# A change to a kernel

A Trainium2 kernel in raw Bass. Each change is traced through the code before it is run; then its result is given, and at the end why.

## The inputs

From the reference program:

~~~python
kernel_name = 'mk_metaformer_d1_conv_nchw512_r4_29a44b'
_drawn_inputs = setup_inputs
def setup_inputs(seed: int=0):
    np.random.seed(seed)
    _w = jnp.asarray
    def _rec_inputs():
        import jax
        import jax.numpy as jnp
        _gk = jax.random.key(seed)
        x = -0.0003482 + 1 * jax.random.normal(jax.random.fold_in(_gk, 1), (4, 128, 24, 24), jnp.float32)
        return x
    x = _rec_inputs()
    def _L0_conv_setup():
        import jax, jax.numpy as jnp
        import numpy as np
        HEADS = 8
        DIM = 128
        SCALE = (DIM // HEADS) ** (-0.5)
        key = jax.random.key(seed)
        k1, k2, k3, k4 = jax.random.split(key, 4)
        B, C, H, W = (4, DIM, 24, 24)
        x = jax.random.normal(k1, (B, C, H, W), dtype=jnp.float32)
        w_qkv = jax.random.normal(k2, (3 * DIM, DIM), dtype=jnp.float32) * DIM ** (-0.5)
        w_out = jax.random.normal(k3, (DIM, DIM), dtype=jnp.float32) * DIM ** (-0.5)
        b_out = jax.random.normal(k4, (DIM,), dtype=jnp.float32) * 0.01
        return {'x': x, 'w_qkv': w_qkv, 'w_out': w_out, 'b_out': b_out}
    _L0_conv_all = _L0_conv_setup()
    _L0_conv_in = {k: v for k, v in _L0_conv_all.items() if k in ('w_qkv', 'w_out', 'b_out')}
    del _L0_conv_all
    def _L0_ffn_setup():
        import jax, jax.numpy as jnp
        import numpy as np
        K = 2
        key = jax.random.key(seed)
        k1, k2, k3, k4 = jax.random.split(key, 4)
        B, L, D, H, E = (8, 256, 128, 256, 16)
        x = jax.random.normal(k1, (B, L, D), dtype=jnp.float32)
        W_gate = jax.random.normal(k2, (D, E), dtype=jnp.float32) * 0.02
        W1 = jax.random.normal(k3, (E, D, H), dtype=jnp.float32) * 0.02
        W2 = jax.random.normal(k4, (E, H, D), dtype=jnp.float32) * 0.02
        return {'x': x, 'W_gate': W_gate, 'W1': W1, 'W2': W2}
    _L0_ffn_all = _L0_ffn_setup()
    _L0_ffn_in = {k: v for k, v in _L0_ffn_all.items() if k in ('W_gate', 'W1', 'W2')}
    del _L0_ffn_all
    return {'x': x, 'L0_conv_w_qkv': _L0_conv_in['w_qkv'], 'L0_conv_w_out': _L0_conv_in['w_out'], 'L0_conv_b_out': _L0_conv_in['b_out'], 'L0_ffn_W_gate': _L0_ffn_in['W_gate'], 'L0_ffn_W1': _L0_ffn_in['W1'], 'L0_ffn_W2': _L0_ffn_in['W2']}
def setup_inputs(seed=0):
    import zlib
    import numpy as np
    out = dict(_drawn_inputs(seed))
    spreads = {}
    factors = {'L0_conv_b_out': 5.786, 'L0_ffn_W_gate': 8.0, 'L0_ffn_W1': 8.0, 'L0_ffn_W2': 8.0}
    for name, (base, spread) in spreads.items():
        noise = np.random.default_rng([zlib.crc32(name.encode()), seed]).standard_normal(out[name].shape)
        drawn = base * np.exp(spread * noise) if base else spread * noise
        out[name] = jnp.asarray(drawn.astype(out[name].dtype))
    for name, factor in factors.items():
        out[name] = (out[name] * factor).astype(out[name].dtype)
    return out
~~~

## The kernel

This version passes the check below.

~~~python
from contextlib import ExitStack
import numpy as np
import concourse.bass as bass
from concourse import mybir
F32 = mybir.dt.float32
BF16 = mybir.dt.bfloat16
I32 = mybir.dt.int32
U32 = mybir.dt.uint32
ALU = mybir.AluOpType
ACT = mybir.ActivationFunctionType
AX = mybir.AxisListType
P = 128
B, C, H, W = 4, 128, 24, 24
HEADS = 8
HD = C // HEADS
SCALE = HD ** -0.5
E = 16
HID = 256
NHALF = HID // P
EPS_C = 1e-6
EPS_T = 1e-5
TOK = B * H * W
RG = 4
WP = 32
GT = RG * W
NG = 3
CT = NG * GT
CR = NG * RG
NCH = TOK // CT
HF = 2
HQ = HEADS // HF
NP = HEADS // 2
TOPK = 2
TS = 128
CAP = TOK + TS
RW = C + 4
ID, GATE = C, C + 1
NT = (TOPK * TOK + E * (TS - 1)) // TS + 1
XB = 8
WB = 4
HEAD = NT % XB
LOOPS = NT // XB - 1
YROWS = TOPK * TOK
WARM = 40
IN_RANGE = "clamped where the tile table is worked out"
SKIP = 8192
def build(nc, x, w_qkv, w_out, b_out, w_gate, w1, w2, out):
    x_v = x.rearrange("b c h w -> c b (h w)")
    out_v = out.rearrange("b c h w -> c b (h w)")
    slots = nc.dram_tensor("slots", (E * CAP, RW), F32, kind="Internal").ap()
    y_rows = nc.dram_tensor("y_rows", (YROWS, C), F32, kind="Internal").ap()
    ctx = ExitStack()
    with ctx:
        def sb(name, shape, dt=F32):
            return ctx.enter_context(nc.sbuf_tensor(name, shape, dt))
        def sem(name):
            return ctx.enter_context(nc.semaphore(name))
        x_sb = sb("x_sb", [P, TOK])
        t_sb = sb("t_sb", [P, TOK])
        wqkv_sb = sb("wqkv_sb", [P, 3, C])
        wout_sb = sb("wout_sb", [P, C])
        wT = sb("wT", [P, 4, C])
        bo = sb("bo", [P, 1])
        wg = sb("wg", [P, E])
        w_sb = sb("w_sb", [P, E, HID + NHALF * C])
        id_wg = sb("id_wg", [P, P + E])
        ident, wgc = id_wg[:, 0:P], id_wg[:, P:]
        cmat = sb("cmat", [P, P])
        avg = sb("avg", [P, P])
        tri = sb("tri", [GT, GT], BF16)
        ones = sb("ones", [GT, P], BF16)
        hmask = sb("hmask", [P, HEADS])
        kmask = sb("kmask", [P, HQ])
        hscale = sb("hscale", [P, HF, HQ])
        pmask = sb("pmask", [P, 2])
        iota_e = sb("iota_e", [P, E])
        ebase = sb("ebase", [P, E])
        ids = sb("ids", [GT, TOPK, NG])
        chunk_step = sb("chunk_step", [GT, TOPK, NG])
        zero_c = sb("zero_c", [P, 1])
        eps_c = sb("eps_c", [P, 1])
        eps_t = sb("eps_t", [P, 1])
        lnv = sb("lnv", [P, CT])
        lnv2 = sb("lnv2", [GT, NG])
        zeros = sb("zeros", [P, 512], BF16)
        pad_rows = sb("pad_rows", [P, RW])
        padid = sb("padid", [P, 1])
        sq = [sb(f"sq{i}", [P, CT]) for i in range(2)]
        rstd = sb("rstd", [P, CT])
        xn = [sb(f"xn{i}", [P, CR * WP]) for i in range(2)]
        qs = [sb(f"qs{i}", [P, CR * WP]) for i in range(2)]
        km = [sb(f"km{i}", [P, HQ, CT]) for i in range(2)]
        vs = [sb(f"vs{i}", [P, NG * C]) for i in range(2)]
        mx = sb("mx", [P, HF * NG * HQ])
        den = sb("den", [P, HF * NG * HQ])
        rden = sb("rden", [P, HF * NG * HQ])
        es = [sb(f"es{i}", [P, HF * NG * HQ, W]) for i in range(2)]
        ex = [sb(f"ex{i}", [P, HF * NG * HQ, WP]) for i in range(2)]
        exT = [sb(f"exT{i}", [P, HF * NG * HQ, WP]) for i in range(2)]
        av0 = sb("av0", [P, CT])
        o_sb = [sb(f"o_sb{i}", [P, CT]) for i in range(2)]
        tc = [sb(f"tc{i}", [P, CT]) for i in range(2)]
        bst = sb("bst", [GT, NG, 6])
        bmv = sb("bmv", [GT, NG, 2])
        nmr = sb("nmr", [GT, NG])
        rstd2 = sb("rstd2", [GT, NG])
        rows = [sb(f"rows{i}", [GT, TOPK, NG, RW]) for i in range(2)]
        lg = sb("lg", [GT, NG, E])
        m8 = sb("m8", [GT, NG, 8])
        i8 = sb("i8", [GT, NG, 8], U32)
        idx = sb("idx", [GT, TOPK, NG])
        nm0 = sb("nm0", [GT, NG])
        dm = sb("dm", [GT, NG])
        junk = sb("junk", [GT, NG, E])
        tl_sb = sb("tl_sb", [GT, NG * (C + E)])
        esum = sb("esum", [GT, NG])
        e2 = sb("e2", [GT, NG])
        oh = sb("oh", [GT, TOPK, NG * E])
        mt = sb("mt", [GT, NG, E], BF16)
        msum = sb("msum", [GT, E])
        macc = sb("macc", [GT, E])
        maccb = sb("maccb", [GT, E], BF16)
        posb = sb("posb", [GT, NG * E])
        prod = sb("prod", [GT, TOPK, NG * E])
        destf = sb("destf", [GT, TOPK * NG])
        dest = [sb(f"dest{i}", [GT, TOPK * NG], U32) for i in range(2)]
        rg = sb("rg", [GT, NG])
        iota_t = sb("iota_t", [P, NT])
        iota_p = sb("iota_p", [P, 1])
        cnt = sb("cnt", [P, E])
        nt_i = sb("nt_i", [P, E], I32)
        nt_f = sb("nt_f", [P, E])
        ct_f = sb("ct_f", [P, E])
        one_e = sb("one_e", [P, E])
        past = sb("past", [P, NT, E + 1])
        tw = sb("tw", [P, NT, E])
        first = sb("first", [P, NT])
        c_t = sb("c_t", [P, NT])
        e_t = sb("e_t", [P, NT])
        j128 = sb("j128", [P, NT])
        start = sb("start", [P, NT])
        skip = sb("skip", [P, NT])
        e_c = sb("e_c", [P, NT])
        rowoff = sb("rowoff", [P, NT], I32)
        woff = sb("woff", [P, NT], I32)
        we = [sb(f"we{i}", [P, HID + NHALF * C]) for i in range(WB)]
        xs = [sb(f"xs{i}", [P, RW]) for i in range(XB)]
        xT = [sb(f"xT{i}", [P, TS]) for i in range(2)]
        hT = [sb(f"hT{i}", [P, NHALF, TS]) for i in range(2)]
        y_sb = [sb(f"y_sb{i}", [P, C]) for i in range(XB)]
        ret = [sb(f"ret{i}", [P, 1], U32) for i in range(XB)]
        gate = [sb(f"gate{i}", [P, 1]) for i in range(XB)]
        NY = TOK // P
        FB = 4
        YB = [(m, min(m + FB, NY)) for m in range(0, NY, FB)]
        yk = sb("yk", [P, TOPK, NY * C])
        ysum = sb("ysum", [P, NY * C])
        fin = x_sb
        ps = ctx.enter_context(nc.psum_tensor("ps", [P, 8 * 512], F32))
        def bank(i, n=512, p=P):
            return ps[0:p, i * 512:i * 512 + n]
        XC_Q, VAR_K, S0, AV0, V_B, PJ_B, TR_B, POS_B = 0, 1, 2, 4, 4, 5, 6, 7
        TL = ps[0:GT, TR_B * 512:TR_B * 512 + NG * (C + E)]
        POS = ps[0:GT, POS_B * 512:POS_B * 512 + NG * E]
        CNT = ps[0:P, POS_B * 512 + 64:POS_B * 512 + 64 + E]
        s_view = ps[:, S0 * 512:(S0 + 2) * 512].rearrange("p (f n) -> p f n", f=HF)[:, :, 0:NG * HQ * W] \
            .rearrange("p f (a j) -> p f a j", j=W)
        av_view = ps[:, AV0 * 512:(AV0 + 4) * 512].rearrange("p (r n) -> p r n", r=RG)[:, :, 0:2 * NG * W] \
            .rearrange("p r (a n) -> p r a n", a=2)
        s_cst = sem("s_cst")
        s_cstv = sem("s_cstv")
        s_free = sem("s_free")
        s_carrier = sem("s_carrier")
        s_masks = sem("s_masks")
        s_xin = [sem(f"s_xin{i}") for i in range(2)]
        s_win = sem("s_win")
        s_wl = sem("s_wl")
        s_pre = sem("s_pre")
        s_wtp = sem("s_wtp")
        s_wt = sem("s_wt")
        s_v = sem("s_v")
        s_xc = sem("s_xc")
        s_sq = sem("s_sq")
        s_var = sem("s_var")
        s_xn = sem("s_xn")
        s_qp = sem("s_qp")
        s_kp = sem("s_kp")
        s_q = sem("s_q")
        s_km = sem("s_km")
        s_vp = sem("s_vp")
        s_vs = sem("s_vs")
        s_s = sem("s_s")
        s_sub = sem("s_sub")
        s_e = sem("s_e")
        s_et = sem("s_et")
        s_av = sem("s_av")
        s_av0 = sem("s_av0")
        s_o = sem("s_o")
        s_pj = sem("s_pj")
        s_t = sem("s_t")
        s_tcp = sem("s_tcp")
        s_lg = sem("s_lg")
        s_tl = sem("s_tl")
        s_st = sem("s_st")
        s_rows = sem("s_rows")
        s_rows2 = sem("s_rows2")
        s_m0 = sem("s_m0")
        s_mt = sem("s_mt")
        s_gx = sem("s_gx")
        s_pos = sem("s_pos")
        s_pb = sem("s_pb")
        s_macc = sem("s_macc")
        s_meta = sem("s_meta")
        s_scat = [sem(f"s_scat{i}") for i in range(2)]
        s_cnt = sem("s_cnt")
        s_tab = sem("s_tab")
        s_ld = [sem(f"s_ld{i}") for i in range(XB)]
        s_trx = sem("s_trx")
        s_xT = sem("s_xT")
        s_h = sem("s_h")
        s_g = sem("s_g")
        s_we = sem("s_we")
        s_yp = sem("s_yp")
        s_y = sem("s_y")
        s_ret = sem("s_ret")
        s_ysc = [sem(f"s_ysc{i}") for i in range(XB)]
        s_yk = [sem(f"s_yk{i}") for i in range(len(YB))]
        s_ys = sem("s_ys")
        s_yt = sem("s_yt")
        s_fin = sem("s_fin")
        s_out = sem("s_out")
        s_rs, s_mx, s_den, s_rden, s_nrm, s_bst, s_bmv, s_rs2, s_lgs, s_m8, s_i8, s_idx, s_oh, s_ms, s_ma, \
            s_pr, s_df, s_rg, s_ids, s_lnv, s_lnv2 = [sem(f"s_{k}") for k in (
                "rs", "mx", "den", "rden", "nrm", "bst", "bmv", "rs2", "lgs", "m8", "i8", "idx", "oh", "ms",
                "ma", "pr", "df", "rg", "ids", "lnv", "lnv2")]
        NCST = 12
        CREDIT = 1
        TPI = 2
        def has(k):
            return not isinstance(k, int) or 0 <= k < NCH
        def steps(eng, step):
            step(0, 0)
            with eng.Fori(0, (NCH - 4) // 2) as i:
                for j in (1, 2):
                    step(i * 2 + j, j % 2)
            for n in range(NCH - 3, NCH):
                step(n, n % 2)
        def tiles(eng, step, last=NT):
            for j in range(HEAD):
                step(0, j)
            with eng.Fori(0, LOOPS) as i:
                for j in range(HEAD, HEAD + XB):
                    step(i, j)
            for t in range(HEAD + LOOPS * XB, last):
                step(0, t)
        def used(i, j):
            return i * 16 + 16 * (j // XB + 1)
        block = ctx.enter_context(nc.Block())
        @block.sync
        def _(sp):
            sp.dma_start(wqkv_sb[:, :, :], w_qkv.rearrange("(a o) c -> o a c", a=3)).then_inc(s_win, 16)
            sp.dma_start(x_sb[:, 0:TOK // B], x_v[:, 0, :]).then_inc(s_xin[0], 16)
            sp.dma_start(wout_sb[:, :], w_out).then_inc(s_win, 16)
            sp.dma_start(bo[:, :], b_out.rearrange("(c a) -> c a", a=1)).then_inc(s_win, 16)
            sp.dma_start(wg[:, :], w_gate).then_inc(s_win, 16)
            sp.dma_start(x_sb[:, TOK // B:].rearrange("c (b n) -> c b n", b=B - 1),
                         x_v[:, 1:, :]).then_inc(s_xin[1], 16)
            sp.wait_ge(s_cstv, 2)
            sp.dma_start(slots.rearrange("(e p) w -> p e w", e=E)[0:TS, :, :],
                         pad_rows[:, :].unsqueeze(1).broadcast_to([P, E, RW])).then_inc(s_pre, 16)
            sp.sem_inc(s_free, TPI)
            with sp.Fori(0, NCH // TPI) as i:
                for c in range(TPI):
                    sp.wait_ge(s_scat[c], i * (16 * TOPK * NG) + 16 * TOPK * NG)
                    sp.sem_inc(s_free, 1)
            sp.wait_ge(s_tab, 1)
            sp.wait_ge(s_pre, 16)
            sp.wait_ge(s_scat[0], 16 * TOPK * NG * NCH // 2)
            sp.wait_ge(s_scat[1], 16 * TOPK * NG * NCH // 2)
            def load(off, i, j):
                sp.dma_start(xs[j % XB][:, :], slots[bass.DynSlice(off, TS), :]).then_inc(s_ld[j % XB], 16)
            def offsets(t, n):
                return nc.values_load_multi_w_load_instructions(
                    rowoff[0:1, bass.ds(t, n)], engines=(sp.engine,), min_val=0, max_val=E * CAP - TS,
                    skip_runtime_bounds_check_because=IN_RANGE)[1]
            for j0 in range(0, XB, 4):
                for j, off in enumerate(offsets(j0, 4)):
                    load(off, 0, j0 + j)
            def reload(i, j, off):
                t = i * XB + j
                sp.wait_ge(s_trx, t + 1)
                sp.wait_ge(s_ret, t + 1)
                load(off, i, j)
            for j, off in enumerate(offsets(XB, HEAD)):
                reload(0, j, off)
            with sp.Fori(0, LOOPS) as i:
                for j0 in range(HEAD, HEAD + XB, 4):
                    for j, off in enumerate(offsets(i * XB + j0 + XB, 4)):
                        reload(i, j0 + j, off)
            for b in range(XB):
                sp.wait_ge(s_ysc[b], 16 * len(range(b, NT, XB)))
            y_v = y_rows.rearrange("(k n p) d -> p k n d", k=TOPK, p=P)
            for b, (n0, n1) in enumerate(YB):
                for k in range(TOPK):
                    sp.dma_start(yk[:, k, n0 * C:n1 * C].rearrange("p (n d) -> p n d", d=C),
                                 y_v[:, k, n0:n1, :]).then_inc(s_yk[b], 16)
            for b in range(B):
                sp.wait_ge(s_fin, -(-(b + 1) * (TOK // B) // (FB * P)))
                sp.dma_start(out_v[:, b, :], fin[:, b * (TOK // B):(b + 1) * (TOK // B)]).then_inc(s_out, 16)
            sp.wait_ge(s_out, 16 * B)
        @block.gpsimd
        def _(pool):
            g = nc.gpsimd
            for free in (s_ids, s_tcp):
                pool.sem_inc(free, CREDIT)
            g.memset(chunk_step[:, :, :], float(CT))
            g.memset(ident[:, :], 0.0).then_inc(s_cst, 1)
            g.memset(tri[:, :], 0.0).then_inc(s_cst, 1)
            g.memset(hmask[:, :], 1.0).then_inc(s_cst, 1)
            pool.wait_ge(s_cst, 3)
            g.affine_select(out=ident[:, :], in_=ident[:, :], compare_op=ALU.not_equal, fill=1.0,
                            base=0, pattern=[[-1, P]], channel_multiplier=1).then_inc(s_cst, 1)
            g.affine_select(out=tri[:, :], in_=tri[:, :], compare_op=ALU.is_ge, fill=1.0,
                            base=0, pattern=[[-1, GT]], channel_multiplier=1).then_inc(s_cst, 1)
            g.affine_select(out=hmask[:, :], in_=hmask[:, :], compare_op=ALU.is_ge, fill=0.0,
                            base=0, pattern=[[-HD, HEADS]], channel_multiplier=1).then_inc(s_cst, 1)
            pool.wait_ge(s_cst, 6)
            g.affine_select(out=hmask[:, :], in_=hmask[:, :], compare_op=ALU.is_ge, fill=0.0,
                            base=HD - 1, pattern=[[HD, HEADS]], channel_multiplier=-1).then_inc(s_cst, 1)
            exact = dict(allow_small_or_imprecise_dtypes=True)
            g.iota(iota_e[:, :], pattern=[[1, E]], base=0, channel_multiplier=0, **exact).then_inc(s_cst, 1)
            g.iota(ebase[:, :], pattern=[[CAP, E]], base=0, channel_multiplier=0, **exact).then_inc(s_cst, 1)
            g.iota(ids[:, :, :], pattern=[[TOK, TOPK], [GT, NG]], base=0, channel_multiplier=1,
                   **exact).then_inc(s_cst, 1)
            g.iota(iota_t[:, :], pattern=[[1, NT]], base=0, channel_multiplier=0, **exact).then_inc(s_cst, 1)
            g.iota(iota_p[:, :], pattern=[[0, 1]], base=0, channel_multiplier=1, **exact).then_inc(s_cst, 1)
            pool.wait_ge(s_pre, 16)
            def step(n, c):
                if has(n):
                    pool.wait_ge(s_t, n + 1)
                    pool.sem_inc(s_carrier, 1)
                    g.tensor_copy(t_sb[:, bass.ds(n * CT, CT)], tc[c][:, :]).then_inc(s_tcp, 1)
                m, o = n - 1, 1 - c
                if has(m):
                    pool.wait_ge(s_rows, m + 1)
                    pool.sem_inc(s_carrier, 1)
                    g.tensor_copy(rows[o][:, 1, :, 0:C], rows[o][:, 0, :, 0:C]).then_inc(s_rows2, 1)
                    pool.wait_ge(s_rows2, m + 1)
                    pool.wait_ge(s_meta, m + 1)
                    g.tensor_tensor(ids[:, :, :], ids[:, :, :], chunk_step[:, :, :], ALU.add).then_inc(s_ids, 1)
                    for k in range(TOPK):
                        for gr in range(NG):
                            g.indirect_dma_start(
                                out=slots[:, :],
                                out_offset=bass.IndirectOffsetOnAxis(
                                    ap=dest[o][:, k * NG + gr:k * NG + gr + 1], axis=0),
                                in_=rows[o][:, k, gr, :], in_offset=None).then_inc(s_scat[o], 16)
            steps(pool, step)
            step(NCH, NCH % 2)
            def scatter_outputs(i, j):
                b = j % XB
                pool.wait_ge(s_y, i * XB + j + 1)
                pool.sem_inc(s_carrier, 1)
                g.indirect_dma_start(
                    out=y_rows[:, :], out_offset=bass.IndirectOffsetOnAxis(ap=ret[b][:, 0:1], axis=0),
                    in_=y_sb[b][:, :], in_offset=None,
                    bounds_check=YROWS - 1, oob_is_err=False).then_inc(s_ysc[b], 16)
            tiles(pool, scatter_outputs)
        @block.scalar
        def _(act):
            a = nc.scalar
            act.dma_start(w_sb[:, :, 0:HID], w1.rearrange("e d h -> d e h")).then_inc(s_wl, 16)
            for f in range(NHALF):
                act.dma_start(w_sb[:, :, HID + f * C:HID + (f + 1) * C],
                              w2[:, f * P:(f + 1) * P, :].rearrange("e p d -> p e d")).then_inc(s_wl, 16)
            act.preload_act_table_set("natural_log_exp_and_others")
            act.wait_ge(s_cst, NCST)
            act.wait_ge(s_wtp, 1)
            a.activation(wT[:, :, :], bank(1).rearrange("p (a c) -> p a c", a=4), ACT.Copy).then_inc(s_wt, 1)
            act.wait_ge(s_wtp, 2)
            a.activation(wgc[:, :], bank(0, E), ACT.Copy).then_inc(s_wt, 1)
            def squares(k, c):
                act.wait_ge(s_xc, k + 1)
                a.activation(sq[c][:, :], bank(XC_Q, CT), ACT.Square).then_inc(s_sq, 1)
            def channel_rstd(k):
                act.wait_ge(s_var, k + 1)
                if not isinstance(k, int) or k > 0:
                    act.wait_ge(s_xn, k)
                a.activation(lnv[:, :], bank(VAR_K, CT), ACT.Ln, bias=eps_c[:, 0:1]).then_inc(s_lnv, 1)
                act.wait_ge(s_lnv, k + 1)
                a.activation(rstd[:, :], lnv[:, :], ACT.Exp, scale=-0.5).then_inc(s_rs, 1)
            def queries(k, c):
                act.wait_ge(s_qp, k + 1)
                a.activation(qs[c][:, :].rearrange("p (a w) -> p a w", w=WP)[:, :, 0:W],
                             bank(XC_Q, CT).rearrange("p (a w) -> p a w", w=W), ACT.Copy).then_inc(s_q, 1)
            def masked_keys(k, c):
                act.wait_ge(s_kp, k + 1)
                for hq in range(HQ):
                    last = a.activation(km[c][:, hq, :], bank(VAR_K, CT), ACT.Identity,
                                        bias=zero_c[:, 0:1], scale=kmask[:, hq:hq + 1])
                last.then_inc(s_km, 1)
            def values(k, c):
                act.wait_ge(s_vp, k + 1)
                a.activation(vs[c][:, :], bank(V_B, NG * C), ACT.Copy).then_inc(s_vs, 1)
            def exps(k, c):
                act.wait_ge(s_sub, k + 1)
                a.activation(ex[c][:, :, 0:W], es[c][:, :, :], ACT.Exp).then_inc(s_e, 1)
            def first_heads(n, c):
                act.wait_ge(s_av, n + 1)
                a.activation(av0[:, :].rearrange("p (r n) -> p r n", r=RG), av_view[:, :, 0, :], ACT.Identity,
                             bias=zero_c[:, 0:1], scale=pmask[:, 0:1]).then_inc(s_av0, 1)
            def token_rows(n):
                act.wait_ge(s_lg, n + 1)
                a.activation(tl_sb[:, :], TL, ACT.Copy).then_inc(s_tl, 1)
            def token_rstd(m):
                act.wait_ge(s_bmv, m + 1)
                a.activation(lnv2[:, :], bmv[:, :, 1], ACT.Ln, bias=eps_t[0:GT, 0:1]).then_inc(s_lnv2, 1)
                act.wait_ge(s_lnv2, m + 1)
                a.activation(rstd2[:, :], lnv2[:, :], ACT.Exp, scale=-0.5).then_inc(s_rs2, 1)
            def normed_rows(m, c):
                act.wait_ge(s_st, m + 1)
                act.wait_ge(s_free, m + 1)
                for gr in range(NG):
                    last = a.activation(rows[c][:, 0, gr, 0:C], tl_sb[:, gr * (C + E):gr * (C + E) + C],
                                        ACT.Identity, bias=nmr[:, gr:gr + 1], scale=rstd2[:, gr:gr + 1])
                last.then_inc(s_rows, 1)
            def gate_exps(m):
                act.wait_ge(s_m0, m + 1)
                for gr in range(NG):
                    a.activation(junk[:, gr, :], lg[:, gr, :], ACT.Exp, bias=nm0[:, gr:gr + 1],
                                 accum_out=esum[:, gr:gr + 1])
                a.activation(e2[:, :], dm[:, :], ACT.Exp).then_inc(s_gx, 1)
            def step(n, c):
                o = 1 - c
                if has(n - 1):
                    token_rstd(n - 1)
                    normed_rows(n - 1, o)
                if has(n + 1):
                    exps(n + 1, o)
                if has(n + 3):
                    squares(n + 3, o)
                    channel_rstd(n + 3)
                if has(n):
                    first_heads(n, c)
                if has(n - 1):
                    gate_exps(n - 1)
                if has(n + 3):
                    queries(n + 3, o)
                    masked_keys(n + 3, o)
                if has(n + 2):
                    values(n + 2, c)
                if has(n):
                    token_rows(n)
            act.wait_ge(s_cstv, 2)
            squares(0, 0)
            channel_rstd(0)
            queries(0, 0)
            masked_keys(0, 0)
            squares(1, 1)
            values(0, 0)
            channel_rstd(1)
            exps(0, 0)
            queries(1, 1)
            masked_keys(1, 1)
            values(1, 1)
            squares(2, 0)
            channel_rstd(2)
            queries(2, 0)
            masked_keys(2, 0)
            steps(act, step)
            step(NCH, NCH % 2)
            def take_xT(i, j):
                act.wait_ge(s_trx, i * XB + j + 1)
                a.activation(xT[j % 2][:, :], bank(j % 2, TS), ACT.Copy).then_inc(s_xT, 1)
            def gelu(i, j):
                act.wait_ge(s_h, i * XB + j + 1)
                a.activation(hT[j % 2][:, :, :].rearrange("p f s -> p (f s)"), bank(2 + j % 2, HID),
                             ACT.Gelu).then_inc(s_g, 1)
            def tile(i, j):
                last = isinstance(i, int)
                if not last or j + 2 < NT:
                    take_xT(i, j + 2)
                if not last or j + 1 < NT:
                    gelu(i, j + 1)
            take_xT(0, 0)
            take_xT(0, 1)
            gelu(0, 0)
            tiles(act, tile)
        @block.vector
        def _(dve):
            v = nc.vector
            for free in (s_pb, s_macc):
                dve.sem_inc(free, CREDIT)
            v.memset(zero_c[:, :], 0.0)
            v.memset(eps_c[:, :], EPS_C)
            v.memset(eps_t[:, :], EPS_T)
            v.memset(zeros[:, :], 0.0)
            v.memset(pad_rows[:, :], 0.0).then_inc(s_cstv, 1)
            dve.wait_ge(s_cstv, 1)
            v.memset(pad_rows[:, ID:ID + 1].bitcast(I32), SKIP)
            v.memset(avg[:, :], 1.0 / C)
            v.memset(ones[:, :], 1.0)
            v.memset(one_e[:, :], 1.0)
            v.memset(macc[:, :], 0.0)
            v.memset(maccb[:, :], 0.0)
            v.memset(past[:, :, 0:1], 1.0)
            for c in range(2):
                v.memset(xn[c][:, :], 0.0)
                v.memset(qs[c][:, :], 0.0)
                v.memset(ex[c][:, :, :], 0.0)
                v.memset(rows[c][:, :, :, C:], 0.0)
            dve.wait_ge(s_cst, NCST)
            for f in range(HF):
                v.tensor_scalar(hscale[:, f, :], hmask[:, f * HQ:(f + 1) * HQ], SCALE, None,
                                ALU.mult).then_inc(s_masks, 1)
            v.tensor_reduce(pmask[:, :], hmask[:, :].rearrange("c (p a) -> c a p", a=2), AX.X,
                            ALU.add).then_inc(s_masks, 1)
            dve.wait_ge(s_masks, 3)
            v.tensor_tensor(kmask[:, :], hscale[:, 0, :], hscale[:, 1, :], ALU.add)
            v.tensor_scalar(cmat[:, :], ident[:, :], -1.0 / C, None, ALU.add).then_inc(s_cstv, 1)
            def layer_norm(k, c):
                dve.wait_ge(s_rs, k + 1)
                v.tensor_tensor(xn[c][:, :].rearrange("p (a w) -> p a w", w=WP)[:, :, 0:W],
                                bank(XC_Q, CT).rearrange("p (a w) -> p a w", w=W),
                                rstd[:, :].rearrange("p (a w) -> p a w", w=W), ALU.mult).then_inc(s_xn, 1)
            NS = HF * NG * HQ
            def row_max(k, c):
                dve.wait_ge(s_s, k + 1)
                v.tensor_reduce(mx[:, :].rearrange("p (f a) -> p f a", f=HF), s_view, AX.X,
                                ALU.max).then_inc(s_mx, 1)
                dve.wait_ge(s_mx, k + 1)
                v.tensor_tensor(es[c][:, :, :].rearrange("p (f a) j -> p f a j", f=HF), s_view,
                                mx[:, :].rearrange("p (f a) -> p f a", f=HF).unsqueeze(3)
                                .broadcast_to([P, HF, NG * HQ, W]), ALU.subtract).then_inc(s_sub, 1)
            def row_sum(k, c):
                dve.wait_ge(s_e, k + 1)
                v.tensor_reduce(den[:, :], ex[c][:, :, 0:W], AX.X, ALU.add).then_inc(s_den, 1)
                dve.wait_ge(s_den, k + 1)
                v.reciprocal(rden[:, :], den[:, :]).then_inc(s_rden, 1)
            def normalise(k, c):
                dve.wait_ge(s_rden, k + 1)
                v.tensor_tensor(ex[c][:, :, 0:W], ex[c][:, :, 0:W],
                                rden[:, :].unsqueeze(2).broadcast_to([P, NS, W]), ALU.mult).then_inc(s_nrm, 1)
            def turn(k, c):
                dve.wait_ge(s_nrm, k + 1)
                v.transpose(exT[c][:, :, :].rearrange("p a w -> p (a w)"),
                            ex[c][:, :, :].rearrange("p a w -> p (a w)")).then_inc(s_et, 1)
            def attn_out(n, c):
                dve.wait_ge(s_av0, n + 1)
                v.scalar_tensor_tensor(o_sb[c][:, :].rearrange("p (r n) -> p r n", r=RG), av_view[:, :, 1, :],
                                       pmask[:, 1:2], av0[:, :].rearrange("p (r n) -> p r n", r=RG),
                                       ALU.mult, ALU.add).then_inc(s_o, 1)
            def residual(n, c):
                dve.wait_ge(s_pj, n + 1)
                if not isinstance(n, int) or n >= 2:
                    dve.wait_ge(s_tcp, n - 1 + CREDIT)
                v.scalar_tensor_tensor(tc[c][:, :], bank(PJ_B, CT), bo[:, 0:1], x_sb[:, bass.ds(n * CT, CT)],
                                       ALU.add, ALU.add).then_inc(s_t, 1)
            def token_stats(m):
                dve.wait_ge(s_tl, m + 1)
                for gr in range(NG):
                    last = v.bn_stats(bst[:, gr, :], tl_sb[:, gr * (C + E):gr * (C + E) + C])
                last.then_inc(s_bst, 1)
                dve.wait_ge(s_win, 64)
                dve.wait_ge(s_bst, m + 1)
                for gr in range(NG):
                    last = v.bn_aggr(bmv[:, gr, :], bst[:, gr, :])
                last.then_inc(s_bmv, 1)
            def mean_term(m):
                dve.wait_ge(s_bmv, m + 1)
                dve.wait_ge(s_rs2, m + 1)
                v.scalar_tensor_tensor(nmr[:, :], bmv[:, :, 0], -1.0, rstd2[:, :], ALU.mult,
                                       ALU.mult).then_inc(s_st, 1)
            def top2(m):
                v.tensor_tensor(lg[:, :, :], tl_sb[:, :].rearrange("p (g e) -> p g e", g=NG)[:, :, C:],
                                rstd2[:, :].unsqueeze(2).broadcast_to([GT, NG, E]), ALU.mult).then_inc(s_lgs, 1)
                dve.wait_ge(s_win, 64)
                dve.wait_ge(s_lgs, m + 1)
                for gr in range(NG):
                    last = v.max(m8[:, gr, :], lg[:, gr, :])
                last.then_inc(s_m8, 1)
                dve.wait_ge(s_win, 64)
                dve.wait_ge(s_m8, m + 1)
                for gr in range(NG):
                    last = v.max_index(i8[:, gr, :], m8[:, gr, :], lg[:, gr, :])
                last.then_inc(s_i8, 1)
                v.tensor_tensor(dm[:, :], m8[:, :, 1], m8[:, :, 0], ALU.subtract)
                v.tensor_scalar(nm0[:, :], m8[:, :, 0], -1.0, None, ALU.mult).then_inc(s_m0, 1)
                dve.wait_ge(s_i8, m + 1)
                v.tensor_copy(idx[:, :, :], i8[:, :, 0:TOPK].rearrange("p g k -> p k g")).then_inc(s_idx, 1)
                dve.wait_ge(s_idx, m + 1)
                v.tensor_tensor(oh[:, :, :].rearrange("p k (g e) -> p (k g) e", e=E),
                                iota_e[0:GT, :].unsqueeze(1).broadcast_to([GT, TOPK * NG, E]),
                                idx[:, :, :].rearrange("p k g -> p (k g)").unsqueeze(2)
                                .broadcast_to([GT, TOPK * NG, E]), ALU.is_equal).then_inc(s_oh, 1)
                dve.wait_ge(s_oh, m + 1)
                v.tensor_tensor(mt[:, :, :].rearrange("p g e -> p (g e)"), oh[:, 0, :], oh[:, 1, :],
                                ALU.add).then_inc(s_mt, 1)
            def slot_rows(m, c):
                dve.wait_ge(s_mt, m + 1)
                v.tensor_reduce(msum[:, :], mt[:, :, :].rearrange("p g e -> p e g"), AX.X,
                                ALU.add).then_inc(s_ms, 1)
                dve.wait_ge(s_pos, m + 1)
                v.tensor_tensor(posb[:, :].rearrange("p (g e) -> p g e", g=NG),
                                POS.rearrange("p (g e) -> p g e", g=NG),
                                ebase[0:GT, :].unsqueeze(1).broadcast_to([GT, NG, E]), ALU.add).then_inc(s_pb, 1)
                dve.wait_ge(s_ms, m + 1)
                v.tensor_tensor(macc[:, :], macc[:, :], msum[:, :], ALU.add).then_inc(s_ma, 1)
                dve.wait_ge(s_pb, m + 1 + CREDIT)
                v.tensor_tensor(prod[:, :, :], oh[:, :, :], posb[:, :].unsqueeze(1)
                                .broadcast_to([GT, TOPK, NG * E]), ALU.mult).then_inc(s_pr, 1)
                dve.wait_ge(s_ma, m + 1)
                v.tensor_copy(maccb[:, :], macc[:, :]).then_inc(s_macc, 1)
                dve.wait_ge(s_pr, m + 1)
                v.tensor_reduce(destf[:, :], prod[:, :, :].rearrange("p k (g e) -> p (k g) e", e=E), AX.X,
                                ALU.add).then_inc(s_df, 1)
                dve.wait_ge(s_gx, m + 1)
                v.reciprocal(rg[:, :], esum[:, :]).then_inc(s_rg, 1)
                dve.wait_ge(s_free, m + 1)
                dve.wait_ge(s_df, m + 1)
                v.tensor_copy(dest[c][:, :], destf[:, :])
                dve.wait_ge(s_ids, m + CREDIT)
                v.tensor_copy(rows[c][:, :, :, ID].bitcast(U32), ids[:, :, :])
                dve.wait_ge(s_rg, m + 1)
                v.tensor_copy(rows[c][:, 0, :, GATE], rg[:, :])
                v.tensor_tensor(rows[c][:, 1, :, GATE], rg[:, :], e2[:, :], ALU.mult).then_inc(s_meta, 1)
            def step(n, c):
                o = 1 - c
                if has(n - 1):
                    token_stats(n - 1)
                    mean_term(n - 1)
                if has(n + 1):
                    row_max(n + 1, o)
                    row_sum(n + 1, o)
                if has(n - 1):
                    top2(n - 1)
                if has(n + 3):
                    layer_norm(n + 3, o)
                if has(n):
                    attn_out(n, c)
                if has(n + 1):
                    normalise(n + 1, o)
                if has(n):
                    residual(n, c)
                if has(n + 1):
                    turn(n + 1, o)
                if has(n - 1):
                    slot_rows(n - 1, o)
            dve.wait_ge(s_win, 64)
            layer_norm(0, 0)
            row_max(0, 0)
            layer_norm(1, 1)
            row_sum(0, 0)
            normalise(0, 0)
            turn(0, 0)
            layer_norm(2, 0)
            steps(dve, step)
            step(NCH, NCH % 2)
            step = [0]
            def then(ins):
                step[0] += 1
                ins.then_inc(s_v, 1)
                dve.wait_ge(s_v, step[0])
            dve.wait_ge(s_cnt, 1)
            then(v.tensor_copy(cnt[:, :], CNT))
            then(v.tensor_scalar(nt_i[:, :], cnt[:, :], float(TS - 1), None, ALU.add))
            then(v.tensor_scalar(nt_i[:, :], nt_i[:, :], TS.bit_length() - 1, None, ALU.logical_shift_right))
            then(v.tensor_copy(nt_f[:, :], nt_i[:, :]))
            then(v.tensor_tensor_scan(ct_f[:, :], one_e[:, :], nt_f[:, :], 0.0, ALU.mult, ALU.add))
            shape = [P, NT, E]
            then(v.tensor_tensor(past[:, :, 1:E + 1], iota_t[:, :].unsqueeze(2).broadcast_to(shape),
                                 ct_f[:, :].unsqueeze(1).broadcast_to(shape), ALU.is_ge))
            then(v.tensor_reduce(e_t[:, :], past[:, :, 1:E + 1], AX.X, ALU.add))
            then(v.tensor_tensor(tw[:, :, :], past[:, :, 1:E + 1], nt_f[:, :].unsqueeze(1).broadcast_to(shape),
                                 ALU.mult))
            then(v.tensor_reduce(first[:, :], tw[:, :, :], AX.X, ALU.add))
            then(v.tensor_tensor(tw[:, :, :], past[:, :, 0:E], past[:, :, 1:E + 1], ALU.subtract))
            then(v.tensor_tensor(tw[:, :, :], tw[:, :, :], cnt[:, :].unsqueeze(1).broadcast_to(shape), ALU.mult))
            then(v.tensor_reduce(c_t[:, :], tw[:, :, :], AX.X, ALU.add))
            then(v.tensor_tensor(j128[:, :], iota_t[:, :], first[:, :], ALU.subtract))
            then(v.tensor_scalar(j128[:, :], j128[:, :], float(TS), None, ALU.mult))
            then(v.scalar_tensor_tensor(start[:, :], c_t[:, :], -float(TS), j128[:, :], ALU.add, ALU.min))
            then(v.tensor_scalar(start[:, :], start[:, :], 0.0, None, ALU.max))
            then(v.tensor_scalar(skip[:, :], e_t[:, :], float(E), float(TS), ALU.is_equal, ALU.mult))
            then(v.tensor_tensor(skip[:, :], skip[:, :], j128[:, :], ALU.add))
            then(v.tensor_tensor(skip[:, :], skip[:, :], start[:, :], ALU.subtract))
            then(v.tensor_scalar(skip[:, :], skip[:, :], iota_p[:, 0:1], float(SKIP), ALU.is_gt, ALU.mult))
            then(v.tensor_scalar(e_c[:, :], e_t[:, :], float(E - 1), None, ALU.min))
            v.tensor_scalar(woff[:, :], e_c[:, :], float(HID + NHALF * C), None, ALU.mult)
            v.scalar_tensor_tensor(rowoff[:, :], e_c[:, :], float(CAP), start[:, :], ALU.mult,
                                   ALU.add).then_inc(s_tab, 1)
            dve.wait_ge(s_tab, 1)
            def ahead(off, i, j):
                b = j % XB
                dve.wait_ge(s_ld[b], used(i, j))
                if j >= XB:
                    dve.wait_ge(s_ysc[b], used(i, j - XB))
                elif not isinstance(i, int):
                    dve.wait_ge(s_ysc[b], i * 16)
                v.tensor_copy(gate[b][:, :], xs[b][:, GATE:GATE + 1])
                v.tensor_tensor(ret[b][:, :], xs[b][:, ID:ID + 1].bitcast(U32), skip[:, bass.ds(i * XB + j, 1)],
                                ALU.add).then_inc(s_ret, 1)
                v.tensor_copy(we[j % WB][:, :], w_flat[:, bass.ds(off, HID + NHALF * C)]).then_inc(s_we, 1)
            def expert_offsets(t, n):
                return nc.values_load_multi_w_load_instructions(
                    woff[0:1, bass.ds(t, n)], engines=(dve.engine,), min_val=0,
                    max_val=(E - 1) * (HID + NHALF * C), skip_runtime_bounds_check_because=IN_RANGE)[1]
            def tile(i, j, off):
                b = j % XB
                if off is not None:
                    ahead(off, i, j + 2)
                dve.wait_ge(s_yp, i * XB + j + 1)
                v.tensor_scalar(y_sb[b][:, :], bank(6 + j % 2, C), gate[b][:, :], None,
                                ALU.mult).then_inc(s_y, 1)
            dve.wait_ge(s_wl, 16 * (1 + NHALF))
            w_flat = w_sb[:, :, :].rearrange("p e n -> p (e n)")
            offs = expert_offsets(0, HEAD + 2)
            ahead(offs[0], 0, 0)
            ahead(offs[1], 0, 1)
            for j in range(HEAD):
                tile(0, j, offs[j + 2])
            with dve.Fori(0, LOOPS) as i:
                for j0 in range(HEAD, HEAD + XB, 4):
                    for j, off in enumerate(expert_offsets(i * XB + j0 + 2, 4)):
                        tile(i, j0 + j, off)
            t0 = HEAD + LOOPS * XB
            for j0 in range(t0, NT, 4):
                offs = expert_offsets(j0 + 2, min(4, NT - j0 - 2))
                for j in range(4):
                    tile(0, j0 + j, offs[j] if j < len(offs) else None)
            for b, (n0, n1) in enumerate(YB):
                dve.wait_ge(s_yk[b], 16 * TOPK)
                v.tensor_tensor(ysum[:, n0 * C:n1 * C], yk[:, 0, n0 * C:n1 * C], yk[:, 1, n0 * C:n1 * C],
                                ALU.add).then_inc(s_ys, 1)
            for b, (n0, n1) in enumerate(YB):
                dve.wait_ge(s_yt, b + 1)
                v.tensor_tensor(fin[:, n0 * P:n1 * P], ps[:, n0 * P:n1 * P], t_sb[:, n0 * P:n1 * P],
                                ALU.add).then_inc(s_fin, 1)
        @block.tensor
        def _(pe):
            mm = nc.tensor.matmul
            pe.wait_ge(s_cstv, 1)
            for _ in range(WARM):
                mm(bank(7), zeros[:, 0:P], zeros[:, :], start=True, stop=True)
            pe.wait_ge(s_cst, NCST)
            pe.wait_ge(s_win, 64)
            for k in range(3):
                nc.tensor.transpose(ps[:, 512 + k * C:512 + (k + 1) * C], wqkv_sb[:, k, :], ident[:, :])
            nc.tensor.transpose(ps[:, 512 + 3 * C:512 + 4 * C], wout_sb[:, :], ident[:, :]).then_inc(s_wtp, 1)
            pe.wait_ge(s_cstv, 2)
            mm(bank(0, E), cmat[:, :], wg[:, :], start=True, stop=True).then_inc(s_wtp, 1)
            pe.wait_ge(s_wt, 2)
            pe.wait_ge(s_xin[0], 16)
            def centre(k):
                if not isinstance(k, int) or k > 0:
                    pe.wait_ge(s_q, k)
                mm(bank(XC_Q, CT), cmat[:, :], x_sb[:, bass.ds(k * CT, CT)], start=True,
                   stop=True).then_inc(s_xc, 1)
            def variance(k, c):
                pe.wait_ge(s_sq, k + 1)
                if not isinstance(k, int) or k > 0:
                    pe.wait_ge(s_km, k)
                mm(bank(VAR_K, CT), avg[:, :], sq[c][:, :], start=True, stop=True).then_inc(s_var, 1)
            def query_proj(k, c):
                pe.wait_ge(s_xn, k + 1)
                mm(bank(XC_Q, CT), wT[:, 0, :], xn[c][:, :].rearrange("p (a w) -> p a w", w=WP)[:, :, 0:W],
                   start=True, stop=True).then_inc(s_qp, 1)
            def key_proj(k, c):
                mm(bank(VAR_K, CT), wT[:, 1, :], xn[c][:, :].rearrange("p (a w) -> p a w", w=WP)[:, :, 0:W],
                   start=True, stop=True).then_inc(s_kp, 1)
            def value_rows(k, c):
                if isinstance(k, int) and k == 1:
                    pe.wait_ge(s_vs, 1)
                elif not isinstance(k, int) or k > 1:
                    pe.wait_ge(s_o, k - 1)
                for gr in range(NG):
                    last = mm(ps[:, V_B * 512 + gr * C:V_B * 512 + (gr + 1) * C], xn[c][:, gr * P:(gr + 1) * P],
                              wT[:, 2, :], start=True, stop=True)
                last.then_inc(s_vp, 1)
            def scores(k, c):
                if not isinstance(k, int) or k > 0:
                    pe.wait_ge(s_sub, k)
                pe.wait_ge(s_q, k + 1)
                pe.wait_ge(s_km, k + 1)
                pe.sem_inc(s_carrier, 1)
                for gr in range(NG):
                    for r in range(RG):
                        row = gr * RG + r
                        for f in range(HF):
                            col = (S0 + f) * 512 + gr * HQ * W
                            last = mm(ps[r * 32:(r + 1) * 32, col:col + HQ * W],
                                      qs[c][f * 64:(f + 1) * 64, row * WP:(row + 1) * WP],
                                      km[c][f * 64:(f + 1) * 64, :, row * W:(row + 1) * W],
                                      start=True, stop=True)
                last.then_inc(s_s, 1)
            def attend_ready(n):
                pe.wait_ge(s_vs, n + 2 if has(n + 1) else n + 1)
                if not isinstance(n, int) or n > 0:
                    pe.wait_ge(s_tl, n)
                    pe.wait_ge(s_pb, n - 1 + CREDIT)
                pe.wait_ge(s_et, n + 1)
                pe.sem_inc(s_carrier, 1)
            def attend(n, c, gr):
                for p in range(NP):
                    for r in range(RG):
                        a0 = (2 * p // HQ) * NG * HQ + gr * HQ + 2 * p % HQ
                        out_ap = av_view[p * 32:(p + 1) * 32, r, :, gr * W:(gr + 1) * W]
                        last = mm(out_ap, vs[c][r * 32:(r + 1) * 32, gr * C + p * 32:gr * C + (p + 1) * 32],
                                  exT[c][r * 32:(r + 1) * 32, a0:a0 + 2, 0:W], start=True, stop=True)
                if gr == NG - 1:
                    last.then_inc(s_av, 1)
            def out_proj(n, c):
                pe.wait_ge(s_o, n + 1)
                mm(bank(PJ_B, CT), wT[:, 3, :],
                   o_sb[c][:, :].rearrange("p (r g i) -> p g r i", r=RG, g=NG), start=True, stop=True).then_inc(s_pj, 1)
            def token_major(n, c):
                pe.wait_ge(s_t, n + 1)
                for gr in range(NG):
                    last = mm(TL[:, gr * (C + E):(gr + 1) * (C + E)], tc[c][:, gr * GT:(gr + 1) * GT],
                              id_wg[:, :], start=True, stop=True)
                last.then_inc(s_lg, 1)
            def places(m):
                pe.wait_ge(s_macc, m + CREDIT)
                pe.wait_ge(s_mt, m + 1)
                for gr in range(NG):
                    col = POS[:, gr * E:(gr + 1) * E]
                    mm(col, ones[:, 0:GT], maccb[:, :], start=True, stop=False)
                    for before in range(gr):
                        mm(col, ones[:, 0:GT], mt[:, before, :], start=False, stop=False)
                    last = mm(col, tri[:, :], mt[:, gr, :], start=False, stop=True)
                last.then_inc(s_pos, 1)
            def step(n, c):
                o = 1 - c
                if has(n + 1):
                    scores(n + 1, o)
                if has(n):
                    attend_ready(n)
                    attend(n, c, 0)
                if has(n + 3):
                    centre(n + 3)
                if has(n):
                    attend(n, c, 1)
                if has(n + 3):
                    variance(n + 3, o)
                if has(n):
                    attend(n, c, 2)
                if has(n + 3):
                    query_proj(n + 3, o)
                    key_proj(n + 3, o)
                if has(n):
                    out_proj(n, c)
                if has(n - 1):
                    places(n - 1)
                if has(n + 2):
                    value_rows(n + 2, c)
                if has(n):
                    token_major(n, c)
            def stage1(k, c):
                variance(k, c)
                query_proj(k, c)
                key_proj(k, c)
            centre(0)
            stage1(0, 0)
            pe.wait_ge(s_xin[1], 16)
            centre(1)
            scores(0, 0)
            value_rows(0, 0)
            stage1(1, 1)
            value_rows(1, 1)
            centre(2)
            stage1(2, 0)
            steps(pe, step)
            step(NCH, NCH % 2)
            pe.wait_ge(s_macc, NCH + CREDIT)
            mm(CNT, ones[:, :], maccb[:, :], start=True, stop=True).then_inc(s_cnt, 1)
            def rows_T(i, j):
                pe.wait_ge(s_ld[j % XB], used(i, j))
                nc.tensor.transpose(bank(j % 2, TS), xs[j % XB][:, 0:C], ident[:, :]).then_inc(s_trx, 1)
            def hidden(i, j):
                pe.wait_ge(s_we, i * XB + j + 1)
                pe.wait_ge(s_xT, i * XB + j + 1)
                for f in range(NHALF):
                    last = mm(ps[:, (2 + j % 2) * 512 + f * TS:(2 + j % 2) * 512 + (f + 1) * TS],
                              we[j % WB][:, f * P:(f + 1) * P], xT[j % 2][:, :], start=True, stop=True)
                last.then_inc(s_h, 1)
            def outputs(i, j):
                if isinstance(i, int) and j == NT - 1:
                    pe.wait_ge(s_y, NT - 2)
                pe.wait_ge(s_g, i * XB + j + 1)
                for f in range(NHALF):
                    last = mm(bank(6 + j % 2, C), hT[j % 2][:, f, :],
                              we[j % WB][:, HID + f * C:HID + (f + 1) * C], start=(f == 0), stop=(f == NHALF - 1))
                last.then_inc(s_yp, 1)
            def tile(i, j):
                last = isinstance(i, int)
                if not last or j + 2 < NT:
                    rows_T(i, j + 2)
                if not last or j + 1 < NT:
                    hidden(i, j + 1)
                outputs(i, j)
            rows_T(0, 0)
            rows_T(0, 1)
            hidden(0, 0)
            tiles(pe, tile)
            pe.wait_ge(s_y, NT)
            for b, (n0, n1) in enumerate(YB):
                pe.wait_ge(s_ys, b + 1)
                for m in range(n0, n1):
                    last = nc.tensor.transpose(ps[:, m * P:(m + 1) * P], ysum[:, m * C:(m + 1) * C], ident[:, :])
                last.then_inc(s_yt, 1)
_INS = ["x", "L0_conv_w_qkv", "L0_conv_w_out", "L0_conv_b_out", "L0_ffn_W_gate", "L0_ffn_W1", "L0_ffn_W2"]
def kernel(**inputs):
    import concourse.bacc as bacc
    from concourse.bass_utils import run_bass_kernel_spmd
    nc = bacc.Bacc("TRN2", target_bir_lowering=False, num_devices=1)
    arrays, args = {}, []
    for name in _INS:
        a = np.ascontiguousarray(inputs[name])
        arrays[f"in_{name}"] = a
        args.append(nc.dram_tensor(f"in_{name}", a.shape, mybir.dt.from_np(a.dtype), kind="ExternalInput").ap())
    out = nc.dram_tensor("out_x", (B, C, H, W), F32, kind="ExternalOutput").ap()
    build(nc, *args, out)
    r = run_bass_kernel_spmd(nc, [arrays], core_ids=[0])
    return r.results[0]["out_x"]
~~~

## The check

Each version is built for the chip and then run in the instruction-level simulator with its race detector on. The run must end, and the outputs must be finite and agree with the reference within bounds. A version can fail by a data race, a semaphore race, a deadlock, NaN or inf, wrong values, a read of memory that it has not written, or a refusal by the build. The simulator fills memory that was never written with NaN and refuses most reads of bytes that still belong to an earlier tile. The race detector takes semaphore waits and drains, with what follows from them, as order. Queue order serves between TensorE's matmuls and transposes, except in the row-tile case below; on another engine it does not order a compute instruction's write after an earlier compute instruction's read, whatever the distance. It also counts as data races, when nothing orders them, two engines on one PSUM bank and 32-partition quadrant, reads included; two matmuls from different row tiles of one tiling mode into one bank and quadrant; and two Pool instructions in which different Q7 cores both read or both write the same 16 partitions, the cores being counted from each operand's start partition. A wait on an engine's compute instruction covers its earlier compute instructions. Most reads of SBUF or PSUM bytes last written under another tensor's name are refused, padding included.

## Change 1, to the kernel above

~~~diff
--- before.py
+++ after.py
@@ -434,16 +434,16 @@
                 o = 1 - c
                 if has(n - 1):
                     token_rstd(n - 1)
+                if has(n + 3):
+                    squares(n + 3, o)
+                if has(n - 1):
                     normed_rows(n - 1, o)
+                if has(n + 3):
+                    channel_rstd(n + 3)
                 if has(n + 1):
                     exps(n + 1, o)
-                if has(n + 3):
-                    squares(n + 3, o)
-                    channel_rstd(n + 3)
                 if has(n):
                     first_heads(n, c)
-                if has(n - 1):
-                    gate_exps(n - 1)
                 if has(n + 3):
                     queries(n + 3, o)
                     masked_keys(n + 3, o)
@@ -451,6 +451,8 @@
                     values(n + 2, c)
                 if has(n):
                     token_rows(n)
+                if has(n - 1):
+                    gate_exps(n - 1)
             act.wait_ge(s_cstv, 2)
             squares(0, 0)
             channel_rstd(0)
@@ -571,9 +573,10 @@
                 dve.wait_ge(s_rs2, m + 1)
                 v.scalar_tensor_tensor(nmr[:, :], bmv[:, :, 0], -1.0, rstd2[:, :], ALU.mult,
                                        ALU.mult).then_inc(s_st, 1)
-            def top2(m):
+            def logits(m):
                 v.tensor_tensor(lg[:, :, :], tl_sb[:, :].rearrange("p (g e) -> p g e", g=NG)[:, :, C:],
                                 rstd2[:, :].unsqueeze(2).broadcast_to([GT, NG, E]), ALU.mult).then_inc(s_lgs, 1)
+            def top2(m):
                 dve.wait_ge(s_win, 64)
                 dve.wait_ge(s_lgs, m + 1)
                 for gr in range(NG):
@@ -629,19 +632,21 @@
                 if has(n - 1):
                     token_stats(n - 1)
                     mean_term(n - 1)
+                    logits(n - 1)
                 if has(n + 1):
                     row_max(n + 1, o)
-                    row_sum(n + 1, o)
-                if has(n - 1):
-                    top2(n - 1)
                 if has(n + 3):
                     layer_norm(n + 3, o)
+                if has(n + 1):
+                    row_sum(n + 1, o)
                 if has(n):
                     attn_out(n, c)
                 if has(n + 1):
                     normalise(n + 1, o)
                 if has(n):
                     residual(n, c)
+                if has(n - 1):
+                    top2(n - 1)
                 if has(n + 1):
                     turn(n + 1, o)
                 if has(n - 1):
@@ -849,12 +854,12 @@
                     key_proj(n + 3, o)
                 if has(n):
                     out_proj(n, c)
-                if has(n - 1):
-                    places(n - 1)
                 if has(n + 2):
                     value_rows(n + 2, c)
                 if has(n):
                     token_major(n, c)
+                if has(n - 1):
+                    places(n - 1)
             def stage1(k, c):
                 variance(k, c)
                 query_proj(k, c)
~~~

### Trace

1. Hunks in order.
 - ACT `step`: `squares(n+3)` (bank 0, `sq`) goes ahead of `normed_rows(n-1)`. `channel_rstd(n+3)` (bank 1, `lnv`, `rstd`) goes ahead of `exps(n+1)`. `gate_exps(n-1)` (`lg`, `junk`, `esum`, `e2`) goes last, after `token_rows(n)`.
 - DVE: `top2` is split. `logits` (`tl_sb`, `rstd2`, `lg`, `s_lgs`) runs straight after `mean_term`.
 - DVE `step`: `layer_norm(n+3)` goes ahead of `row_sum(n+1)`, and the rest of `top2` goes after `residual(n)`.
 - PE `step`: `places(n-1)` (bank 7) goes after `token_major(n)`.
 No shape or semaphore count changes, and no wait is dropped.

2. Trip counts: TOK=2304 and CT=288 give NCH=8. `steps` runs n=0, then 1 to 4 in the loop, then 5, 6, 7, with `step(8)` as the tail. The n+3 parts exist for n=0..4.

3. Deadlock around the ACT front at n=1? `squares(4)` needs `s_xc`>=5 from `centre(4)`, behind `attend_ready(1)`: `s_vs`>=3 (values(2), ACT step 0), `s_tl`>=1 (token_rows(0)), `s_pb`>=1 (credit), `s_et`>=2 (turn(1), DVE step 0). All belong to earlier steps. `normed_rows(0)` needs `s_st`>=1, which DVE gives before `row_max`, and `s_free`>=1. Nothing here points back.

4. Does `channel_rstd(n+3)` before `exps(n+1)` cross with DVE? It needs `s_var`>=n+4. `variance(n+3)` needs `s_sq` (now earlier) and `s_km`>=n+3 (previous step). Its `s_xn`>=n+3 is layer_norm(n+2), also the previous step. DVE does row_max, layer_norm, row_sum; ACT does rstd, exps. The orders match.

5. Does the late pair cross? PE: token_major(n), then places(n-1). DVE: residual(n), top2(n-1), turn, slot_rows(n-1). ACT: token_rows(n), gate_exps(n-1). token_major needs residual; places needs `s_mt` from top2; gate_exps needs `s_m0` from top2; slot_rows needs `s_pos` and `s_gx`. The chain is acyclic. At n=8 only places(7), gate_exps(7), top2(7) and slot_rows(7) remain of these, with the same shape.

6. Pool and sync at n=4: slot_rows(3) needs `s_ids`>=4, given by Pool step 3 after `s_t`>=4 and meta(2) (DVE step 3). `s_free`>=4 needs the scatters of chunks 0 and 1, both issued by Pool step 2. Residual(4) needs `s_tcp`>=4, copies 0..2. All are earlier.

7. Is `lg` overwritten too early by logits(n-1)? Its last readers are gate_exps(n-2) and max_index(n-2). slot_rows(n-2) holds DVE on `s_gx`>=n-1, and top2(n-2) waited on `s_i8`. Closed by `dve.wait_ge(s_gx, m + 1)`.

8. Inputs of logits: `tl_sb` follows `s_tl`; `rstd2` follows `s_rs2`, waited in mean_term. The next `tl_sb` write, token_rows(n), waits on `s_lg`>=n+1, which follows residual(n), after logits on DVE. It also covers normed_rows(n-1) on ACT, through `s_av0` into attn_out. The next `rstd2` write waits on `s_bmv`>=n+1, later still.

9. Gate buffers: gate_exps(n-1) rewrites `esum`, `e2`, `junk` after `s_m0`>=n, behind slot_rows(n-2), whose reads come earlier on DVE. `nm0` and `dm` are rewritten after `s_gx`>=n-1. `m8` readers precede the idx copy, and `s_idx` was waited on.

10. Bank 7: places(n-1) now writes late. attend(n) readers ended by `s_o`>=n+1, waited in out_proj. attend(n+1) waits on `s_pb`>=n+1: the credit plus chunks 0..n-1, so POS(n-1) has been read. token_major writes bank 6, also behind `s_o`. CNT follows `s_macc`>=9, after the last `posb` read.

11. Other banks and tiles: layer_norm(n+3) reads bank 0 after `s_rs`, which covers squares; query_proj waits on `s_xn`. `xn[o]` was last read by value_rows(n+1), before variance(n+3) on PE. `sq[o]` was last read by variance(n+1), before centre(n+3), whose `s_xc` is waited on. `lnv` rewriting waits on `s_xn`, past the earlier Exp.

12. DVE's own scratch: `mx` of chunk n is done by `s_e` in row_sum(n), ahead of row_max(n+1). `den` and `rden` closed through `s_rden` and `s_nrm`. `mt` was read by places(n-2), and slot_rows(n-2) waited on `s_pos`. `bmv` reads of mean_term precede the logits whose `s_lgs` top2 awaits.

13. Weighing: values do not change, since the arithmetic is only moved. The riskiest new access is the early `lg` write against gate_exps(n-2), now last on ACT; the `s_gx` wait in slot_rows closes it. The forecast is a pass.

Verdict before the run: it passes the check (chance of passing: 94 in 100).

### Result

The version passed the check.

## Why change 1 passed

A near version failed with a data race:

~~~text
RaceCondition: Single-core race (core 0)
WRITE(tl_sb) without proper synchronization with prior op READ(tl_sb) which is DVE instruction #59, but this WRITE is only synchronized with DVE instructions through #58.
Prior Instruction I-1123 : DVE TensorTensor out=[dt.float32@lg_set:[[48, 96], [1, 48]]] in=[dt.float32@tl_sb_set+128:[[432, 96], [144, 3], [1, 16]], dt.float32@rstd2_set:[[3, 96], [1, 3], [0, 16]]] op=AluOpType.mult  update:S[s_lgs]++1
Current Instruction I-777 : ACT Activation wait:S[s_lg]>=R[Activation_tmp_763] out=[dt.float32@tl_sb_set:[[432, 96], [1, 432]]] in=[dt.float32@ps_set+3072:[[4096, 96], [1, 432]], 0, 1, 0] func=ActivationFunctionType.Copy  update:S[s_tl]++1
~~~

From that version to this one:

~~~diff
--- before.py
+++ after.py
@@ -574,7 +574,8 @@
                 v.scalar_tensor_tensor(nmr[:, :], bmv[:, :, 0], -1.0, rstd2[:, :], ALU.mult,
                                        ALU.mult).then_inc(s_st, 1)
-            def top2(m):
+            def logits(m):
                 v.tensor_tensor(lg[:, :, :], tl_sb[:, :].rearrange("p (g e) -> p g e", g=NG)[:, :, C:],
                                 rstd2[:, :].unsqueeze(2).broadcast_to([GT, NG, E]), ALU.mult).then_inc(s_lgs, 1)
+            def top2(m):
                 dve.wait_ge(s_win, 64)
                 dve.wait_ge(s_lgs, m + 1)
@@ -632,4 +633,5 @@
                     token_stats(n - 1)
                     mean_term(n - 1)
+                    logits(n - 1)
                 if has(n + 1):
                     row_max(n + 1, o)
~~~

The weak place is `tl_sb`. DVE reads its logit columns, and ACT's `token_rows(n)` overwrites it once `act.wait_ge(s_lg, n + 1)` passes. The latest DVE instruction that this wait leads back to is reached through `token_major(n)`, which holds `pe.wait_ge(s_t, n + 1)`, and `s_t` is raised by `residual(n)`. The check's rule that a wait on an engine's compute instruction covers its earlier compute instructions decides the case: only DVE reads issued before `residual(n)` are ordered ahead of the overwrite.

This version calls `logits(n - 1)` right after `mean_term(n - 1)`, well before `residual(n)`, so the read is covered. The selection work left in `top2` reads `lg` and `m8`, not `tl_sb`, and may stand after `residual(n)`.

In the near version the same `tensor_tensor` was still the first line of `top2`. The message names it as the prior READ(tl_sb), DVE instruction #59, raising `s_lgs`. The current write is the Activation Copy waiting on `s_lg`, synchronised with DVE only through #58, which is likely `residual(n)`. In the kernel before the change `top2(n - 1)` came before `residual(n)`, and that placement protected the read; `places(n - 1)`, with its wait on `s_mt`, also stood ahead of `token_major(n)` on PE and covered it.

On a chip. No chip run of this version is shown, and a pass in the simulator leaves that open.

The trace in hindsight. The forecast was right. Step 8 decided it: the next `tl_sb` write waits on `s_lg`>=n+1, "which follows residual(n), after logits on DVE". The near version's message shows exactly this chain failing once the read sits behind `residual(n)`. Step 13 ranks the early `lg` write as the riskiest access. Its guard holds too: `slot_rows(n-2)` waits for `s_gx`>=n-1. The recounts agree: `s_pb`>=n+1 for attend(n+1), `s_macc`>=9, and `s_ids`, `s_free` and `s_tcp` all >=4 at n=4. The run settles the deadlock doubts of steps 3 to 6 for the simulator.

To carry over. When a block is moved past the instruction whose semaphore releases another engine's overwrite, check each buffer the block reads. Unless another wait on the way to the overwrite covers it, a read that must stay covered has to be issued before that releasing instruction, even if the rest of the block can move.
